# A change to a kernel

A Trainium2 kernel in raw Bass for eight cores. Each change is traced through the code before it is run; then its result is given, and at the end why.

## The inputs

From the reference program:

~~~python
kernel_name = 'mk_recurrent_d1_jaxref_2048_30f04d'
~~~

The reference program's inputs, by name, type and shape, before any split over the cores:

~~~text
L0_attn_x: float32 [8, 2048, 2048]
L0_attn_Wq: float32 [2048, 2048]
L0_attn_Wk: float32 [512, 2048]
L0_attn_Wv: float32 [512, 2048]
L0_attn_Wo: float32 [2048, 2048]
L0_attn_q_norm_w: float32 [128]
L0_attn_k_norm_w: float32 [128]
L0_attn_Wrq: float32 [384, 2048]
L0_attn_Wrk: float32 [384, 2048]
L0_attn_graph_scale: float32 [12]
L0_ffn_gate_w: float32 [5632, 2048]
L0_ffn_up_w: float32 [5632, 2048]
L0_ffn_down_w: float32 [2048, 5632]
L0_ffn_gate_s: float32 [5632]
L0_ffn_up_s: float32 [5632]
L0_ffn_down_s: float32 [2048]
~~~

## The kernel

This version passes the check below. Parts that the changes do not touch are left out, as marked.

~~~python
import numpy as np
import ml_dtypes
from contextlib import ExitStack
import concourse.bass as bass
import concourse.mybir as mybir
from concourse.bass_utils import run_bass_kernel_spmd
F32 = mybir.dt.float32
BF16 = mybir.dt.bfloat16
AF = mybir.ActivationFunctionType
ALU = mybir.AluOpType
AX = mybir.AxisListType
S = 2048
# ... lines 13 to 17 left out
NIC = INTER // 128
# ... lines 19 to 37 left out
NSTEP = NIC
# ... lines 39 to 49 left out
NGO = 4
# ... lines 51 to 113 left out
def build_program():
# ... lines 115 to 145 left out
    with ExitStack() as L0:
# ... lines 147 to 152 left out
        gates_c, ups_c = cf[:, 17:17 + NIC], cf[:, 17 + NIC:17 + 2 * NIC]
        qnw_eff = sbuf("c_qnweff", [128, 1], F32)
        gs_half = sbuf("c_gshalf", [128, 1], F32)
        gsb = sbuf("c_gsb", [128, 12], F32)
        actcst = sbuf("c_actcst", [128, 8], F32)
        lnst = sbuf("st_ln", [128, 4 * 32], F32)
        maxq2 = sbuf("st_maxq2", [128, 64], F32)
        mst = sbuf("st_m", [128, 20], F32)
        mrb = sbuf("st_mrb", [128, 80], F32)
        kv2 = sbuf("st_kv2", [128, 8], F32)
        kvm = sbuf("st_kvm", [128, 4], F32)
        rst = sbuf("st_r", [128, 12], F32)
        rm = sbuf("st_rm", [128, 6], F32)
        rbc = sbuf("st_rbc", [128, 24], F32)
        rb12 = sbuf("st_rb12", [128, 12], F32)
        bneg = sbuf("st_bneg", [128, 64], F32)
        for i, v in enumerate((EPS_LN, EPS_RMS, 1e-30, BMARGIN2)):
            nc.const_aps.register(F32, v, actcst[:, i:i + 1])
        abase = (nc.sbuf_base + 31) // 32 * 32
        arena = sbuf("arena", [128, 204 * KB // 2], BF16)
        at = lambda n, kb, sh, dt: nc.alloc_sbuf_tensor_at(n, sh, dt, offset=abase + kb * KB)
        xn = at("xn", 0, [128, NEC * S], BF16)
        ring = at("ring", 64, [128, NSLOT * PIECE], BF16)
        hfm2 = at("hfm2", 132, [128, 20 * 1024], BF16)
        sg = at("sg", 88, [128, 2 * 1024], F32)
        downs_b = at("downs_b", 88, [128, 2 * 512], F32)
        xs1 = at("xs1", 104, [128, 3 * 4096], BF16)
        xs2 = at("xs2", 176, [128, 2 * 4096], BF16)
        snap = at("snap", 128, [128, 2 * 512], F32)
        snap1 = at("snap1", 172, [128, 512], F32)
        snap2 = at("snap2", 202, [128, 512], F32)
        w52 = [at("w52_0", 192, [128, 2048], BF16), at("w52_1", 96, [128, 2048], BF16)]
        w67 = [at("w67_0", 196, [128, 2048], BF16), at("w67_1", 100, [128, 2048], BF16)]
        w1 = [at("w1_0", 200, [128, 1024], BF16), at("w1_1", 174, [128, 1024], BF16)]
# ... lines 187 to 192 stand in the diff
        bres = [at(f"bres{i}", (76, 104, 108, 112, 116, 120, 124, 176, 180)[i], [128, PIECE], BF16)
                for i in range(9)]
        bstr = at("bstr", 192, [128, NSB * 1024], BF16)
        c21 = at("c21", 202, [128, 512], F32)
        xt = at("xt", 88, [128, 4 * E], F32)
        xnt = at("xnt", 120, [128, 2 * E], BF16)
        vst = [at("vst0", 128, [128, 4 * 512], BF16), at("vst1", 192, [128, 4 * 512], BF16)]
        cosf = at("cosf", 132, [128, S], F32)
        sinf = at("sinf", 140, [128, S], F32)
        usq = at("usq", 148, [128, 2 * 1024], BF16)
        usq2 = at("usq2", 152, [128, 2 * 1024], BF16)
        urs = at("urs", 156, [128, 2 * 1024], F32)
        uln = at("uln", 164, [128, 1024], F32)
        uhat = at("uhat", 168, [128, 2 * 1024], BF16)
        ut1 = at("ut1", 172, [128, 1024], F32)
        ut2 = at("ut2", 200, [128, 1024], F32)
        wvs = at("wvs", 176, [128, 4 * PIECE], BF16)
        uout = at("uout", 192, [128, 4 * 1024], BF16)
        rout = at("rout", 96, [128, 4 * 1024], BF16)
        kvt = at("kvt", 0, [128, 8 * 2048], BF16)
        rkn = at("rkn", 32, [128, 8 * 512], BF16)
        rks = at("rks", 112, [128, 4 * 1024], BF16)
        qg = [at("qg0", 104, [128, 8 * 512], BF16), at("qg1", 96, [128, 8 * 512], BF16)]
        oring = at("oring", 64, [128, NOS * PIECE], BF16)
        rqn = [at("rqn0", 176, [128, 8 * 512], BF16), at("rqn1", 40, [128, 8 * 512], BF16)]
        rqs = [at("rqs0", 120, [128, 4 * 512], BF16), at("rqs1", 48, [128, 4 * 512], BF16)]
        pt = at("pt", 52, [128, 3 * 2048], BF16)
        ob = at("ob", 128, [128, 2 * NH * 512], BF16)
        acc = at("acc", 160, [128, 1024], F32)
        hilo = at("hilo", 200, [128, 2 * 1024], BF16)
        rcp = at("rcp", 164, [128, 2 * 512], F32)
        wtmp = at("wtmp", 168, [128, 2 * 512], F32)
        gws = [at("gw0", 172, [128, 4 * 512], BF16), at("gw1", 124, [128, 4 * 512], BF16)]
        xw = at("xw", 184, [128, NXW * 512], F32)
# ... lines 227 to 233 left out
        with ExitStack() as PC:
            fps = PC.enter_context(nc.psum_tensor("f_ps", [128, 4096], F32))
# ... lines 236 to 252 left out
        rS = [sem(f"rS{i}") for i in range(2)]
        bA = sem("bA"); bO = sem("bO"); bL = sem("bL"); bN = sem("bN"); bD = sem("bD")
        bP = sem("bP"); bB = sem("bB")
        fP = sem("fP"); fA = sem("fA"); fC = sem("fC"); fW = sem("fW"); fX = sem("fX")
        fSi = sem("fSi"); fH = sem("fH"); xnS = sem("xnS"); xnL = sem("xnL")
        fD = sem("fD"); dT = sem("dT"); dV = sem("dV"); gE = sem("gE")
        dA = sem("dA"); dB = sem("dB"); dC = sem("dC"); dO = sem("dO"); wC = sem("wC")
        bresL = [sem(f"bresL_{i}") for i in range(9)]; sL = [sem(f"sL{i}") for i in range(NSB)]
        b11L = [sem(f"b11L{i}") for i in range(NPC)]
        gS = [sem(f"gS{i}") for i in range(NGO)]
        kL = sem("kL"); qL = [sem("qL0"), sem("qL1")]; rL = [sem("rL0"), sem("rL1")]
        eC = sem("eC"); eEx = sem("eEx"); eTr = sem("eTr"); eQ = sem("eQ")
        eSc = sem("eSc"); eRc = sem("eRc"); eNo = sem("eNo")
        eSm = sem("eSm"); eAc = sem("eAc"); eHl = sem("eHl")
        oC = sem("oC"); oL = [sem(f"oL{i}") for i in range(NOS)]; oW = sem("oW"); oT = sem("oT"); oV = sem("oV"); oY = sem("oY")
        wL = [sem(f"wL{i}") for i in range(NXW)]; yS = [sem(f"yS{i}") for i in range(NXW)]
        def ring_ap(i, a, n):
            o = (i % NSLOT) * PIECE + a
            return ring[:, o:o + n]
        def piece_loaded(eng, i):
            skipped = 1 if i >= P_F1 and i % NSLOT in (0, 1) else 0
            eng.wait_ge(ringL[i % NSLOT], 16 * (i // NSLOT + 1 - skipped))
        def piece_source(i):
            if i < P_Q:
                return wk_h, i - P_K
            if i < P_R:
                return wq_h, i - P_Q
            if i < P_F:
                return wr_h, i - P_R
            j = i - (P_F if i < P_F1 else P_F1)
            return (wg_h, wu_h)[j // 2 % 2], j // 4 + NROW * (j % 2)
        def piece_used(eng, i):
            if i < P_F:
                eng.wait_ge(uM, 2 * (i + 1))
            else:
# ... lines 288 to 293 stand in the diff
            eng.wait_ge(oL[i % NOS], 16 * (i // NOS + 1))
        def o_used(eng, i):
            ge, hq = i // 4, i % 4
            if ge >= 12 and ge < 15:
                eng.wait_ge((oT if hq == 3 else oW), (4 if hq == 3 else 12) * ge + 4 * (hq % 3) + 4)
            elif hq == 3:
                eng.wait_ge(oT, 4 * (ge + 1))
            else:
                eng.wait_ge(oW, 3 * (4 * ge + 3) + hq + 1)
        def unit(u):
            if u < NKU:
                return "k", u // 2, u % 2
            if u < NQK:
                return "q", (u - NKU) // 2, u % 2
            return "r", (u - NQK) // 2, u % 2
        def value_slot(t):
            o = t % 4 * 512
            return vst[t % NVS // 4][:, o:o + 512]
        def hidden_home(ic):
            if ic < 8:
                return xn, ic * S + 1024, S
            if ic < NROW:
                return xn, 8 * S + (ic - 8) * 1024, 1024
            j = ic - NROW
            if j < 20:
                return hfm2, j * 1024, 1024
            return xn, 8 * S + (j - 20 + 14) * 1024, 1024
        def hidden(ic, a, n):
            t, o, _ = hidden_home(ic)
            return t[:, o + a:o + a + n]
        def hidden_block(t, i, j):
            h, o, stride = hidden_home(NROW * i + 4 * j)
            return _ap(h, o + 512 * t, [[h.shape[1], 128], [stride, chunks(j)], [1, 512]])
        def b11_home(j):
            h, o, stride = hidden_home(NROW + 4 * j)
# ... lines 329 to 351 left out
                return bres[b22_slot(d, hp // 2)][:, o:o + 512]
            if DOWN[k] == "M2":
                j, cc = hp // 2, hp % 2 * 2 + c
                if d % 2:
                    h, o = b11_home(j)
                    return h[:, o + cc * 1024:o + cc * 1024 + 512]
                return bres[b11_slot(j)][:, cc * 512:(cc + 1) * 512]
            o = down_b(d, k, hp) % 4 * 1024 + c * 512
            return bring[:, o:o + 512]
        def down_bank(d, k, t):
            b = 4 * ((d + k) % 2) + t
            return dps[:, b * 512:(b + 1) * 512]
        def down_pair_used(eng, d, k, hp):
            q = 7 * d + k
            if hp < NHP - 1:
                eng.wait_ge(fD, 10 * q + hp + 1)
            else:
                eng.wait_ge(dT, 4 * (q + 1))
        def b22_loaded(eng, d, j):
            eng.wait_ge(bresL[b22_slot(d, j)], 16 * b22_loads(d))
        def b11_loaded(eng, d, j):
            if d % 2:
                eng.wait_ge(b11L[j], 16 * (d // 2 + 1))
            else:
                eng.wait_ge(bresL[b11_slot(j)], 16 * b11_loads(d, j))
        def stream_loaded(eng, d, k, hp):
            n = down_s(d, k, hp)
            eng.wait_ge(sL[n % NSB], 16 * (n // NSB + 1))
        def c22_tile(t):
            return c22[t // 2][:, t % 2 * 512:(t % 2 + 1) * 512]
        def c11_tile(t):
            return c11[:, t * 512:(t + 1) * 512]
        def keys(kv, j):
            o = (2 * kv + j // 8) * 2048 + j % 8 * 128
            return kvt[:, o:o + 128]
# ... lines 387 to 392 stand in the diff
            half, m = n // NSTEP, n % NSTEP
            i = (P_F, P_F1)[half] + 2 * m
            return i, i + 1
        def step_set(n):
            return n % 2
        def xsum(i):
            return (xs1, xs1, xs1, xs2, xs2)[i][:, (0, 1, 2, 0, 1)[i] * 4096:
                                                ((0, 1, 2, 0, 1)[i] + 1) * 4096]
        def product_weights(n, k, ec):
            pc0, pc1 = step_pieces(n)
            w = step_set(n)
            c = ec * 128
            return {"A11": lambda: ring_ap(pc0, c, 128),
                    "A22": lambda: ring_ap(pc1, 1024 + c, 128),
                    "S1": lambda: w1[w][:, c:c + 128],
                    "S5": lambda: w52[w][:, c:c + 128],
                    "S2": lambda: w52[w][:, 1024 + c:1024 + c + 128],
                    "S6": lambda: w67[w][:, c:c + 128],
                    "S7": lambda: w67[w][:, 1024 + c:1024 + c + 128]}[PRODUCTS[k]]()
        def product_tokens(k, ec):
            name = PRODUCTS[k]
            if name == "S2":
                return xn[:, ec * S:ec * S + 512]
            if name == "S5":
                return xn[:, ec * S + 512:ec * S + 1024]
            i = {"S1": 0, "A11": 1, "A22": 2, "S6": 3, "S7": 4}[name]
            return xsum(i)[:, ec * 512:(ec + 1) * 512]
        def kv_of(h):
            return h // 4
        def load_q(eng, p, half):
            eng.dma_start(
                out=qg[half][:, :],
                in_=_ap(spq_h, (group_of(p) * NH + 8 * half) * 128 * 512,
                        [[512, 128], [128 * 512, 8], [1, 512]]),
            ).then_inc(qL[half], 16)
        def load_rq(eng, p):
            b = p % 2
            g = group_of(p)
            for r in range(4):
                for oc in (1, 2):
                    eng.dma_start(
# ... lines 434 to 437 left out
            for a in range(2):
                for k, src in enumerate((sprq_h, sprks_h)):
                    eng.dma_start(
# ... lines 441 to 443 left out
        with nc.Block("main") as block:
            @block.gpsimd
            def _(gpsimd):
# ... lines 447 to 478 left out
                def load_b22(d, j):
                    half = d // 2
                    if d % 2 == 0 and j == 0:
                        gpsimd.wait_ge(fP, 7 * (NSTEP * half + NSTEP - 1))
                    elif d % 2 == 0:
                        gpsimd.wait_ge(fP, 7 * (NSTEP * half + NSTEP - 1) + (0, 2, 2, 1, 1, 5)[j])
# ... lines 485 to 492 left out
                def load_b11(d, j):
# ... lines 494 to 503 left out
                    else:
                        gpsimd.wait_ge(fP, 7 * NSTEP * (d // 2 + 1))
# ... lines 506 to 509 left out
                def load_stream(d, k):
                    i, h = {"M3": (0, 1), "M7": (1, 0), "M6": (0, 1), "M4": (1, 0)}[DOWN[k]]
                    for hp in range(NHP):
# ... lines 513 to 519 left out
                        else:
                            gpsimd.wait_ge(fP, 7 * (NSTEP * (d // 2) + NSTEP - 1))
# ... lines 522 to 526 left out
                def down_half(half):
                    d = 2 * half
# ... lines 529 to 568 left out
                for i in range(NGO):
                    gpsimd.wait_ge(gS[i], 16 * (64 // NGO))
# ... lines 571 to 578 left out
            def _(sync):
# ... lines 580 to 619 left out
                    elif kind == "q":
                        sync.wait_ge(uO, u + 1)
                        sync.dma_start(
                            out=_ap(spq_h, (2 * hh * NH + oc) * 128 * 512,
                                    [[512, 128], [NH * 128 * 512, 2], [1, 512]]),
                            in_=_ap(uout, (u % 4) * 1024, [[4096, 128], [512, 2], [1, 512]]),
                        ).then_inc(uS[u % 4], 16)
                    else:
                        sync.wait_ge(uH, u + 1)
                        r = u - NQK
                        first = (sprq_h, sprk_h)[oc // 3]
                        sync.dma_start(
                            out=_ap(first, (oc % 3) * 128 * S + hh * 1024, [[S, 128], [1, 1024]]),
                            in_=rout[:, (r % 2) * 2048:(r % 2) * 2048 + 1024],
                        ).then_inc(rS[r % 2], 16)
                        if oc % 3 == 0:
                            second = (sprqu_h, sprks_h)[oc // 3]
                            sync.dma_start(
                                out=_ap(second, hh * 1024, [[S, 128], [1, 1024]]),
                                in_=rout[:, (r % 2) * 2048 + 1024:(r % 2) * 2048 + 2048],
                            ).then_inc(rS[r % 2], 16)
                sync.wait_ge(bA, 1)
                for l in range(4):
                    sync.dma_start(out=_ap(bst_h, l * 6, [[6, 1], [1, 6]]),
                                   in_=rm[32 * l:32 * l + 1, :]).then_inc(bO, 16)
                for l in range(4):
                    sync.dma_start(out=_ap(mst_h, l * 20, [[20, 1], [1, 20]]),
                                   in_=mst[32 * l:32 * l + 1, :]).then_inc(bO, 16)
                sync.wait_ge(bO, 128)
                sync.dma_start(out=mrb[:, :], in_=_ap(mst_h, 0, [[0, 128], [1, 80]])
                               ).then_inc(bL, 16)
                sync.dma_start(out=rbc[:, :], in_=_ap(bst_h, 0, [[0, 128], [1, 24]])
                               ).then_inc(bL, 16)
                def store_g(n):
                    hh, t, e = output_tile(n)
# ... lines 655 to 661 stand in the diff
                        sync.wait_ge(fH, NIC * (d // 2 + 1))
                    else:
                        sync.wait_ge(dO, 16 * d)
                    sync.dma_start(
                        out=downs_b[:, :],
                        in_=_ap(downs_h, d % 2 * 512, [[0, 128], [1024, 2], [1, 512]])
                    ).then_inc(iD, 16)
                def load_x_quadrant(out, t, e):
                    sync.dma_start(
                        out=out,
                        in_=_ap(xnh_h, 8 * e * 1024 + 512 * t,
                                [[NEC * 1024, 128], [1024, 8], [1, 512]]),
                    ).then_inc(xnL, 16)
                def load_relations():
                    for h in range(4):
                        for a in range(2):
                            for k, src in enumerate((sprk_h, sprqu_h)):
                                sync.dma_start(
                                    out=rks[64 * a + 32 * k:64 * a + 32 * k + 32,
                                            h * 1024:(h + 1) * 1024],
                                    in_=_ap(src, 32 * h * S + a * 128,
                                            [[S, 32], [256, 8], [1, 128]]),
                                ).then_inc(kL, 16)
                def load_values():
                    sync.wait_ge(dA, down_a(3, 5, 2) + 1)
                    for h in range(4, NGH):
                        for r in range(4):
                            sync.dma_start(
                                out=rkn[32 * r:32 * r + 32, (h - 4) * 512:(h - 3) * 512],
                                in_=_ap(sprk_h, 32 * h * S + r * 128,
                                        [[S, 32], [512, 4], [1, 128]]),
                            ).then_inc(kL, 16)
                        if h == 7:
                            sync.wait_ge(dA, down_a(3, 5, NPC - 1) + 1)
# ... lines 696 to 706 left out
                sync.wait_ge(fP, 7 * NSTEP)
# ... lines 708 to 752 left out
                for i in range(NGO):
                    sync.wait_ge(gS[i], 16 * (64 // NGO))
# ... lines 755 to 775 left out
            def _(tensor):
# ... lines 777 to 787 left out
                def value(t):
# ... lines 789 to 800 left out
                for t in range(NTT):
                    if t >= VLAG:
                        value(t - VLAG)
                    transposes(t)
                for t in range(NTT - VLAG, NTT):
                    value(t)
# ... lines 807 to 862 left out
                def down_product(d, k):
                    half, q = d // 2, 7 * d + k
                    if DOWN[k] == "M3" and d % 2 == 0:
                        tensor.wait_ge(fH, NIC * (half + 1))
                    for hp in range(NHP):
# ... lines 868 to 874 left out
                        for t in range(4):
                            if hp == 0:
                                if k == 0 and d % 2 == 0:
                                    tensor.wait_ge(fSi, NIC * half + 43 + t // 2)
                                elif k == 0:
                                    tensor.wait_ge(dV, 20 * (d - 1) + 12 + t + 1)
                                elif k == 1 and d % 2 == 0:
                                    tensor.wait_ge(fH, NIC * half + 43 + t // 2)
# ... lines 883 to 898 left out
                for half in range(2):
                    for m in range(NSTEP):
                        n = NSTEP * half + m
                        row, up = n // 2, n % 2
                        for k in range(7):
                            if k == 0:
                                piece_loaded(tensor, step_pieces(n)[0])
                                if m < 2:
                                    tensor.wait_ge(fX, (1, 3)[half])
                                if m >= 2:
                                    tensor.wait_ge((fSi, fH)[up], 2 * row)
                                elif half == 0 and m == 0:
                                    tensor.wait_ge(uH, NUNIT)
                                elif half == 0:
                                    tensor.wait_ge(uX, NPAIR + 12)
                                else:
                                    tensor.wait_ge(dV, 20 + 12 + 4 * up + 4)
                            if k == 1:
                                tensor.wait_ge(fW, 3 * n + 1)
                            if k == 2:
                                tensor.wait_ge(fW, 3 * n + 2)
# ... lines 920 to 925 left out
                            if k == 5:
                                tensor.wait_ge(fW, 3 * n + 3)
# ... lines 928 to 930 left out
                            bank = 4 * up + (2, 0, 3, 1, 2, 0, 3)[k]
                            for ec in range(8):
                                mm = tensor.matmul(
                                    fps[:, bank * 512:(bank + 1) * 512],
# ... lines 935 to 940 left out
                    for d in (2 * half, 2 * half + 1):
# ... lines 942 to 1092 left out
                for e in range(4):
# ... lines 1094 to 1096 left out
                    for hq, t in order:
# ... lines 1098 to 1106 left out
                        bank = 4 * (e % 2) + t
                        project(3, e, t, hq, fin[:, bank * 512:(bank + 1) * 512])
            @block.scalar
            def _(scalar):
                scalar.wait_ge(cst, 1)
                def evac_v(t):
# ... lines 1113 to 1115 left out
                    scalar.copy(value_slot(t), vps[:, (t % 2) * 512:(t % 2 + 1) * 512]).then_inc(vE, 1)
                def evac_t(t):
                    scalar.wait_ge(aT, t + 1)
                    scalar.copy(
# ... lines 1120 to 1143 left out
                    po = (u % 2) * 1024
                    scalar.wait_ge(uM, u + 1)
                    if u >= 2:
                        if u - 2 < NQK:
                            scalar.wait_ge(uSm, u - 1)
                        else:
                            scalar.wait_ge(uNS, NPAIR + u - 1 - NQK)
                    scalar.activation(usq[:, po:po + 1024], ups[:, po:po + 1024],
                                      AF.Square).then_inc(uSq, 1)
                    if kind == "r":
                        continue
                    scalar.wait_ge(uSm, u + 1)
                    scalar.activation(uln[:, :], sps[:, :], AF.Ln, bias=EPS_RMS,
                                      scale=1.0 / 128.0).then_inc(uLn, 1)
                    scalar.drain()
                    if u >= 2:
                        scalar.wait_ge(uH, u - 1)
                    scalar.activation(urs[:, po:po + 1024], uln[:, :], AF.Exp,
                                      scale=-0.5).then_inc(uRs, 1)
                    scalar.wait_ge(uH, u + 1)
                    if u >= 2:
                        scalar.wait_ge(uNS, u // 2)
                    scalar.activation(usq2[:, po:po + 1024], uhat[:, po:po + 1024],
                                      AF.Square).then_inc(uN, 1)
                def bounds():
                    scalar.wait_ge(bD, 1)
                    scalar.activation(maxq2[:, :], maxq2[:, :], AF.Ln, bias=1e-30)
                    scalar.activation(kvm[:, :], kvm[:, :], AF.Ln, bias=1e-30)
                    scalar.wait_ge(bL, 32)
                    scalar.activation(rbc[:, :], rbc[:, :], AF.Ln, bias=1e-30).then_inc(bN, 1)
                    scalar.wait_ge(bP, 1)
                    scalar.activation(maxq2[:, :], maxq2[:, :], AF.Exp, scale=0.5, bias=BMARGIN2)
                    scalar.activation(rb12[:, :], rb12[:, :], AF.Exp, scale=0.5,
                                      bias=BMARGIN2).then_inc(bN, 1)
# ... lines 1178 to 1187 stand in the diff
                def top_gates(d):
                    for t in range(4):
                        gate(16 * d + 12 + t, c11_tile(t))
                def down_copies(d, k):
                    if d % 2 and k == 0:
                        scalar.wait_ge(gE, 16 * d)
                    for t in range(4):
                        scalar.wait_ge(dT, 4 * (7 * d + k) + t + 1)
                        scalar.copy((c11_tile, c22_tile)[k](t), down_bank(d, k, t)).then_inc(dC, 1)
                for half in range(2):
# ... lines 1198 to 1219 stand in the diff
                        if up:
                            continue
                        for a in range(2):
                            ic = row % NROW + NROW * a
                            scalar.wait_ge(fC, 3 * n + a + 2)
                            if row >= 1:
                                scalar.wait_ge(fH, 2 * (row - 1) + a + 1)
                            scalar.activation(
                                sg[:, a * 1024:(a + 1) * 1024],
                                fps[:, 1024 * a:1024 * a + 1024],
                                AF.Silu, scale=gates_c[:, ic:ic + 1]).then_inc(fSi, 1)
                    for d in (2 * half, 2 * half + 1):
                        down_copies(d, 0)
                        if d == 0:
                            bounds()
                        down_copies(d, 1)
                        for t in range(4):
# ... lines 1237 to 1244 stand in the diff
                    p, h = x // 16, x % 16
                    if group_of(p) >= VSUM_G:
                        scalar.wait_ge(eSm, vector_heads_before(p, h) + 1)
                    else:
                        scalar.wait_ge(eQ, quads_before(p, h + 1))
                    if x >= 2:
                        scalar.wait_ge(eNo, x - 1)
                    scalar.activation(rcp[:, so:so + 512], sms[:, :], AF.Ln).then_inc(eSc, 1)
                def inverse_sum(x):
                    so = (x % 2) * 512
                    scalar.drain()
                    scalar.activation(rcp[:, so:so + 512], rcp[:, so:so + 512], AF.Exp,
                                      scale=-1.0).then_inc(eRc, 1)
                scalar.wait_ge(bB, 1)
                k = 0
                last = None
                for p in range(NG):
                    g = group_of(p)
                    for h in range(NH):
                        col = 4 * h + g
                        for i in range(g + 1):
                            for a in range(2):
                                scalar.wait_ge(eC, 2 * k + a + 1)
                                if k >= 3:
                                    scalar.wait_ge(eQ, k - 2)
                                    n = vector_read(k - 3)
                                    if n is not None and a == 0:
                                        scalar.wait_ge(eAc, n + 1)
                                lo, n = 0, 1024
                                if i == g:
                                    lo, n = ((0, 896), (256, 384))[a]
                                scalar.activation(
                                    pt[:, (k % 3) * 2048 + a * 1024:
                                       (k % 3) * 2048 + a * 1024 + n],
# ... lines 1279 to 1289 left out
            def _(vector):
# ... lines 1291 to 1308 left out
                def layer_norm(t):
# ... lines 1310 to 1314 left out
                    vector.tensor_scalar(
                        xnt[:, (t % 2) * E:(t % 2 + 1) * E], xt[:, (t % 4) * E:(t % 4 + 1) * E],
                        lnst[:, o + 24:o + 25], lnst[:, o + 27:o + 28],
                        ALU.subtract, ALU.mult).then_inc(aX, 1)
# ... lines 1319 to 1339 left out
                def first_x_sum(i):
# ... lines 1341 to 1344 left out
                    a, b, op = ((x_part(0, 0), x_part(1, 1), ALU.add),
                                (x_part(1, 0), x_part(1, 1), ALU.subtract),
                                (x_part(0, 1), x_part(0, 0), ALU.subtract),
                                (x_part(0, 0), x_part(1, 0), ALU.add),
                                (x_part(0, 1), x_part(1, 1), ALU.add))[i]
# ... lines 1350 to 1352 left out
                def second_x_sum(i):
                    if i == 0:
                        vector.wait_ge(xnL, 64)
                    a, b, op = ((x_part(0, 0), x_part(1, 0), ALU.add),
                                (x_sum_out(3), x_part(1, 0), ALU.subtract),
                                (x_sum_out(4), x_part(0, 0), ALU.subtract),
                                (x_part(0, 0), x_sum_out(3), ALU.add),
                                (x_sum_out(4), x_part(1, 0), ALU.add))[i]
                    if i >= 3:
                        vector.drain()
                    v = vector.tensor_tensor(x_sum_out(i), a, b, op)
                    if i == 4:
                        v.then_inc(fX, 1)
                def weight_sums(n):
                    pc0, pc1 = step_pieces(n)
                    w = step_set(n)
                    piece_loaded(vector, pc0)
                    piece_loaded(vector, pc1)
                    if n == 1:
                        for i in range(2):
                            vector.wait_ge(rS[i], 16 * 8)
                    if n in (NSTEP, NSTEP + 1):
                        vector.wait_ge(fP, 7 * NSTEP)
                    elif n >= 2:
                        vector.wait_ge(fP, 7 * (n - 1))
                    if n == NSTEP + 1:
                        vector.wait_ge(gE, 32)
                    o0, o1 = (pc0 % NSLOT) * PIECE, (pc1 % NSLOT) * PIECE
                    vector.tensor_tensor(w1[w][:, :], ring[:, o0:o0 + 1024],
                                         ring[:, o1 + 1024:o1 + 2048], ALU.add).then_inc(fW, 1)
                    rows = [[NSLOT * PIECE, 128], [o1 - o0, 2], [1, 1024]]
                    vector.tensor_tensor(
                        _ap(w52[w], 0, [[2048, 128], [1024, 2], [1, 1024]]),
                        _ap(ring, o0, rows), _ap(ring, o0 + 1024, rows),
                        ALU.add).then_inc(fW, 1)
                    vector.tensor_tensor(w67[w][:, :], ring[:, o1:o1 + 2048],
                                         ring[:, o0:o0 + 2048], ALU.subtract).then_inc(fW, 1)
# ... lines 1390 to 1396 stand in the diff
                        vector.drain()
                        vector.scalar_tensor_tensor(
                            hidden(ic, 0, 1024), fps[:, 2048 + 1024 * a:3072 + 1024 * a],
# ... lines 1400 to 1420 stand in the diff
                    vector.wait_ge(fP, 7 * n + 7)
                    vector.tensor_tensor(bank(3), bank(3), snap2[:, :], ALU.add).then_inc(fC, 1)
                    if up:
                        hidden_rows(1)
                vector.wait_ge(csL, 32)
                for u in range(NUNIT):
                    kind, oc, hh = unit(u)
                    po = (u % 2) * 1024
                    if u % 2 == 0 and 2 <= u <= NQK:
                        pair_max(u // 2 - 1)
                    if NQK + 1 <= u < NUNIT - 1:
                        relation_max(u - 1)
                    pv = ups[:, po:po + 1024]
                    if kind == "r":
                        r = u - NQK
                        ro = (r % 2) * 2048
                        vector.wait_ge(uSq, u + 1)
                        if r >= 2:
                            vector.wait_ge(rS[r % 2], 16 * r_stores(r - 2))
                        if oc % 3 == 0:
                            if oc < 3:
                                vector.tensor_copy(rout[:, ro + 1024:ro + 2048], pv)
                            else:
                                vector.tensor_scalar(rout[:, ro + 1024:ro + 2048], pv,
                                                     gs_half[:, 0:1], None, ALU.mult)
                        if oc < 3:
                            gc = gs_half[:, 0:1] if oc == 0 else gs_cols[:, oc:oc + 1]
                            vector.tensor_scalar(rout[:, ro:ro + 1024], pv, gc, None,
                                                 ALU.mult).then_inc(uH, 1)
                        else:
                            vector.tensor_copy(rout[:, ro:ro + 1024], pv).then_inc(uH, 1)
                        if r < 5:
                            first_x_sum(r)
                        continue
# ... lines 1455 to 1474 left out
                    vector.tensor_tensor(uout[:, (u % 4) * 1024:(u % 4 + 1) * 1024],
                                         ut1[:, :], ut2[:, :], ALU.add).then_inc(uO, 1)
# ... lines 1477 to 1500 left out
                def bound_products():
                    vector.wait_ge(bN, 1)
                    vector.tensor_tensor(
                        _ap(maxq2, 0, [[64, 128], [16, 4], [1, 16]]),
                        _ap(maxq2, 0, [[64, 128], [16, 4], [1, 16]]),
                        _ap(kvm, 0, [[4, 128], [1, 4], [0, 16]]), ALU.add)
                    vector.tensor_tensor(
                        _ap(rb12, 0, [[12, 128], [1, 4], [4, 3]]),
                        _ap(rbc, 0, [[24, 128], [6, 4], [1, 3]]),
                        _ap(rbc, 3, [[24, 128], [6, 4], [1, 3]]), ALU.add).then_inc(bP, 1)
                def bounds():
# ... lines 1512 to 1515 left out
                    vector.scalar_tensor_tensor(
# ... lines 1517 to 1519 left out
                        ALU.mult, ALU.subtract).then_inc(bB, 1)
                def a_sum(d, k, j):
                    n = down_a(d, k, j)
                    if d % 2 == 0 and k == 0 and j < 3:
                        vector.wait_ge(fP, 7 * (NSTEP * (d // 2) + NSTEP - 2 + j // 2))
# ... lines 1525 to 1528 left out
                    (t0, i0), (t1, i1), op = {
                        "M5": ((0, 0), (0, 1), ALU.add), "M7": ((0, 1), (1, 1), ALU.subtract),
                        "M1": ((0, 0), (1, 1), ALU.add), "M2": ((1, 0), (1, 1), ALU.add),
                        "M6": ((1, 0), (0, 0), ALU.subtract)}[DOWN[k]]
# ... lines 1533 to 1535 left out
                def b_sum(d, k, hp):
                    n, j = down_b(d, k, hp), hp // 2
                    if d % 2 == 0 and k == 1 and hp < 4:
                        vector.wait_ge(fP, 7 * NSTEP * (d // 2 + 1))
# ... lines 1540 to 1551 left out
                    if DOWN[k] == "M3":
                        v = vector.tensor_tensor(out, stream_rows(d, k, hp, 2), b22_rows(d, hp, 2),
                                                 ALU.subtract)
                    elif DOWN[k] == "M7":
                        v = vector.tensor_tensor(out, stream_rows(d, k, hp, 2), b22_rows(d, hp, 2),
                                                 ALU.add)
                    elif DOWN[k] == "M1":
                        v = vector.tensor_tensor(out, b11_rows(d, hp, 2), b22_rows(d, hp, 2),
                                                 ALU.add)
                    elif DOWN[k] == "M6":
                        v = vector.tensor_tensor(out, b11_rows(d, hp, 2), stream_rows(d, k, hp, 2),
                                                 ALU.add)
                    else:
                        v = vector.tensor_tensor(out, stream_rows(d, k, hp, 2), b11_rows(d, hp, 2),
                                                 ALU.subtract)
                    v.then_inc(dB, 1)
                def down_combine(d, k, t):
                    bank, s5, s3 = down_bank(d, k, t), c11_tile(t), c22_tile(t)
                    lo, hi = downs_b[:, 0:512], downs_b[:, 512:1024]
                    if DOWN[k] == "M3":
                        out = c12[:, t % 2 * 512:(t % 2 + 1) * 512]
                        vector.wait_ge(dC, 8 * d + 4 + t + 1)
                        if t >= 2:
                            vector.wait_ge(gE, 16 * d + t - 1)
                        if t == 0:
                            vector.wait_ge(iD, 16 * (d + 1))
                        vector.tensor_tensor(out, s3, s5, ALU.add)
# ... lines 1579 to 1585 left out
                    if DOWN[k] == "M7":
                        vector.tensor_tensor(s5, bank, s5, ALU.subtract).then_inc(dV, 1)
                    elif DOWN[k] == "M1":
                        vector.tensor_tensor(s5, bank, s5, ALU.add)
                        vector.tensor_tensor(s3, bank, s3, ALU.add).then_inc(dV, 1)
                    elif DOWN[k] == "M6":
                        vector.tensor_tensor(s3, bank, s3, ALU.add).then_inc(dV, 1)
                        vector.tensor_tensor(s5, s5, lo, ALU.mult)
                    elif DOWN[k] == "M2":
                        vector.tensor_tensor(s3, s3, bank, ALU.subtract)
                        vector.drain()
                        vector.tensor_tensor(s3, s3, hi, ALU.mult).then_inc(dO, 1)
                    else:
                        vector.tensor_tensor(c21[:, :], bank, lo, ALU.mult).then_inc(dV, 1)
                        vector.drain()
                        vector.tensor_tensor(s3, c21[:, :], s3, ALU.add).then_inc(dO, 1)
                        vector.tensor_tensor(s5, c21[:, :], s5, ALU.add).then_inc(dO, 1)
                def keep_m2(d, t):
                    vector.wait_ge(gE, 16 * d + 4 + t + 1)
# ... lines 1605 to 1628 left out
                for half in range(2):
                    for m in range(NSTEP):
                        if m + 1 < NSTEP:
                            weight_sums(NSTEP * half + m + 1)
                        else:
                            a_sum(2 * half, 0, 0)
                            a_sum(2 * half, 0, 1)
                        combine(NSTEP * half + m)
                    down_step(2 * half)
                    down_step(2 * half + 1)
                    if half == 0:
                        weight_sums(NSTEP)
                    for t in range(4):
                        down_combine(2 * half + 1, 6, t)
                def add_quad(k, i):
                    po = (k % 3) * 2048
                    if i == 0:
                        vector.wait_ge(eEx, 2 * k + 2)
                        vector.drain()
                        vector.tensor_tensor(acc[:, :], pt[:, po:po + 1024],
                                             pt[:, po + 1024:po + 2048],
                                             ALU.add).then_inc(eAc, 1)
                        return
                    for a in range(2):
                        vector.wait_ge(eEx, 2 * k + a + 1)
                        vector.drain()
                        v = vector.tensor_tensor(
                            acc[:, :], acc[:, :],
                            pt[:, po + a * 1024:po + (a + 1) * 1024], ALU.add)
                    v.then_inc(eAc, 1)
                def split_sum(p, h):
# ... lines 1660 to 1663 left out
                    vector.tensor_tensor(acc[:, 0:512], acc[:, 0:512], acc[:, 512:1024], ALU.add)
# ... lines 1665 to 1669 left out
                    vector.tensor_tensor(hilo[:, ho + 512:ho + 1024], acc[:, 0:512],
                                         hilo[:, ho:ho + 512], ALU.subtract).then_inc(eHl, 1)
                def normalise(x):
# ... lines 1673 to 1676 left out
                    if x == 0:
                        vector.wait_ge(gE, 64)
# ... lines 1679 to 1682 left out
                def output(i, acc):
# ... lines 1684 to 1690 left out
                    vector.tensor_tensor(
                        xw[:, s * 512:(s + 1) * 512],
                        wtmp[:, (i % 2) * 512:(i % 2 + 1) * 512],
                        xw[:, s * 512:(s + 1) * 512], ALU.add).then_inc(oY, 1)
# ... lines 1695 to 1722 left out
                for n in range(48, 64):
                    bank = 4 * (n // 4 % 2) + n % 4
                    output(n, fin[:, bank * 512:(bank + 1) * 512])
# ... lines 1726 to 1779 left out
~~~

## The check

Each version is built for the chip and then run in the instruction-level simulator with its race detector on. The run must end, and the outputs must be finite and agree with the reference within bounds. A version can fail by a data race, a semaphore race, a deadlock, NaN or inf, wrong values, a read of memory that it has not written, or a refusal by the build. The simulator fills memory that was never written with NaN and refuses most reads of bytes that still belong to an earlier tile. The race detector takes semaphore waits and drains, with what follows from them, as order. Queue order serves between TensorE's matmuls and transposes, except in the row-tile case below; on another engine it does not order a compute instruction's write after an earlier compute instruction's read, whatever the distance. It also counts as data races, when nothing orders them, two engines on one PSUM bank and 32-partition quadrant, reads included; two matmuls from different row tiles of one tiling mode into one bank and quadrant; and two Pool instructions in which different Q7 cores both read or both write the same 16 partitions, the cores being counted from each operand's start partition. A wait on an engine's compute instruction covers its earlier compute instructions. Most reads of SBUF or PSUM bytes last written under another tensor's name are refused, padding included.

## Change 1, to the kernel above

~~~diff
--- before.py
+++ after.py
@@ -187,6 +187,9 @@
         aring = at("aring", 64, [128, 3 * 2048], BF16)
         bring = at("bring", 80, [128, 4 * 1024], BF16)
         gout = at("gout", 92, [128, NGO * 512], BF16)
+        gtop = {1: at("gtop1", 164, [128, 4 * 512], BF16), 3: at("gtop3", 188, [128, 4 * 512], BF16)}
+        snap_in = at("snap_in", 156, [128, 2 * 512], F32)
+        snap1_in = at("snap1_in", 160, [128, 512], F32)
         c11 = at("c11", 96, [128, 4 * 512], F32)
         c22 = [at("c22_0", 128, [128, 2 * 512], F32), at("c22_1", 172, [128, 2 * 512], F32)]
         c12 = at("c12", 184, [128, 2 * 512], F32)
@@ -288,6 +291,7 @@
                 half = 0 if i < P_F1 else 1
                 j = i - (P_F1 if half else P_F)
                 eng.wait_ge(fP, 7 * (NSTEP * half + j // 2) + 5)
+                eng.wait_ge(fW, 3 * (NSTEP * half + j // 2) + 3)
         def o_slot(i):
             return (i % NOS) * PIECE
         def o_loaded(eng, i):
@@ -387,6 +391,13 @@
         def values(kv, j):
             o = j // 2 * 2048 + 1024 + j % 2 * 512 + kv * 128
             return kvt[:, o:o + 128]
+        def gate_home(n):
+            d, r = n // 16, n % 16
+            if d % 2 and r >= 12:
+                return gtop[d][:, (r - 12) * 512:(r - 11) * 512]
+            return gout[:, n % NGO * 512:(n % NGO + 1) * 512]
+        def snaps(n):
+            return (snap_in, snap1_in) if n == NSTEP else (snap, snap1)
         def gate_slot(s):
             return gws[s // 4][:, s % 4 * 512:(s % 4 + 1) * 512]
         def step_pieces(n):
@@ -655,7 +666,7 @@
                     sync.wait_ge(gE, n + 1)
                     sync.dma_start(
                         out=_ap(spg_h, (hh * 8 + t) * 128 * E + e * 512, [[E, 128], [1, 512]]),
-                        in_=gout[:, (n % NGO) * 512:(n % NGO + 1) * 512],
+                        in_=gate_home(n),
                     ).then_inc(gS[n % NGO], 16)
                 def load_downs(d):
                     if d % 2 == 0:
@@ -1178,10 +1189,9 @@
                 def gate(n, value):
                     d, r = n // 16, n % 16
                     scalar.wait_ge(dO, n + 1 if r < 8 else 16 * d + 9 + r % 4 * 2 + r // 12)
-                    if n >= NGO:
+                    if n >= NGO and not (d % 2 and r >= 12):
                         scalar.wait_ge(gS[n % NGO], 16 * (n // NGO))
-                    scalar.activation(gout[:, (n % NGO) * 512:(n % NGO + 1) * 512],
-                                      value, AF.Silu).then_inc(gE, 1)
+                    scalar.activation(gate_home(n), value, AF.Silu).then_inc(gE, 1)
                 def left_gates(d):
                     for t in range(4):
                         gate(16 * d + 8 + t, c22_tile(t))
@@ -1198,22 +1208,22 @@
                     for m in range(NSTEP):
                         n = NSTEP * half + m
                         row, up = n // 2, n % 2
-                        if half == 1 and m == 0:
-                            scalar.wait_ge(gE, 28)
+                        mid, low = snaps(n)
                         scalar.wait_ge(fP, 7 * n + 1)
                         if n >= 1:
                             scalar.wait_ge(fC, 3 * n - 2)
-                        scalar.copy(snap[:, 0:512], fps[:, 2048 * up + 1024:2048 * up + 1536]
+                        scalar.copy(mid[:, 0:512], fps[:, 2048 * up + 1024:2048 * up + 1536]
                                     ).then_inc(fA, 1)
                         scalar.wait_ge(fP, 7 * n + 2)
                         if n >= 1:
                             scalar.wait_ge(fC, 3 * n - 1)
-                        scalar.copy(snap1[:, :], fps[:, 2048 * up:2048 * up + 512]
+                        scalar.copy(low[:, :], fps[:, 2048 * up:2048 * up + 512]
                                     ).then_inc(fA, 1)
                         scalar.wait_ge(fP, 7 * n + 3)
-                        scalar.copy(snap[:, 512:1024], fps[:, 2048 * up + 1536:2048 * up + 2048]
+                        scalar.copy(mid[:, 512:1024], fps[:, 2048 * up + 1536:2048 * up + 2048]
                                     ).then_inc(fA, 1)
                         if half == 1 and m == 0:
+                            left_gates(1)
                             top_gates(1)
                             for i in range(NGO):
                                 scalar.wait_ge(gS[i], 16 * (32 // NGO))
@@ -1237,8 +1247,8 @@
                             gate(16 * d + t, c12[:, t % 2 * 512:(t % 2 + 1) * 512])
                         for t in range(4):
                             gate(16 * d + 4 + t, c22_tile(t))
-                        left_gates(d)
                         if d != 1:
+                            left_gates(d)
                             top_gates(d)
                 def log_sum(x):
                     so = (x % 2) * 512
@@ -1390,7 +1400,8 @@
                 def combine(n):
                     row, up = n // 2, n % 2
                     bank = lambda b: fps[:, 2048 * up + b * 512:2048 * up + (b + 1) * 512]
-                    p1, q1 = snap[:, 0:512], snap[:, 512:1024]
+                    mid, low = snaps(n)
+                    p1, q1 = mid[:, 0:512], mid[:, 512:1024]
                     def hidden_rows(a):
                         ic = row % NROW + NROW * a
                         vector.wait_ge(fSi, 2 * row + a + 1)
@@ -1400,21 +1411,21 @@
                             ups_c[:, ic:ic + 1], sg[:, a * 1024:(a + 1) * 1024],
                             ALU.mult, ALU.mult).then_inc(fH, 1)
                     vector.wait_ge(fA, 3 * n + 2)
-                    vector.tensor_tensor(snap2[:, :], snap1[:, :], p1, ALU.add)
+                    vector.tensor_tensor(snap2[:, :], low[:, :], p1, ALU.add)
                     vector.wait_ge(fA, 3 * n + 3)
                     vector.drain()
                     vector.tensor_tensor(snap2[:, :], snap2[:, :], q1, ALU.subtract)
                     vector.wait_ge(fP, 7 * n + 4)
-                    vector.tensor_tensor(snap1[:, :], snap1[:, :], bank(1), ALU.subtract)
+                    vector.tensor_tensor(low[:, :], low[:, :], bank(1), ALU.subtract)
                     vector.wait_ge(fP, 7 * n + 5)
                     vector.drain()
-                    vector.tensor_tensor(snap1[:, :], snap1[:, :], bank(2), ALU.add)
+                    vector.tensor_tensor(low[:, :], low[:, :], bank(2), ALU.add)
                     vector.drain()
                     vector.tensor_tensor(fps[:, 2048 * up + 512:2048 * up + 1536],
                                          fps[:, 2048 * up + 512:2048 * up + 1536],
-                                         snap[:, :], ALU.add).then_inc(fC, 1)
+                                         mid[:, :], ALU.add).then_inc(fC, 1)
                     vector.wait_ge(fP, 7 * n + 6)
-                    vector.tensor_tensor(bank(0), snap1[:, :], bank(0),
+                    vector.tensor_tensor(bank(0), low[:, :], bank(0),
                                          ALU.subtract).then_inc(fC, 1)
                     if up:
                         hidden_rows(0)
~~~

### Trace

1. The diff, hunk by hunk.
- New buffers: `gtop1` at 164 KB, `gtop3` at 188, `snap_in` at 156, `snap1_in` at 160.
- `piece_used` gains a wait on `fW`.
- `gate_home` and `snaps` are new helpers.
- `store_g` reads `gate_home(n)`.
- `gate` drops its `gS` wait for top gates of odd d and writes `gate_home(n)`.
- At half 1, m = 0, the scalar queue loses `wait_ge(gE, 28)`, copies into `snaps(n)`, and then runs `left_gates(1)` before `top_gates(1)`.
- The end of the d loop skips `left_gates` for d = 1.
- `combine` uses `mid` and `low`.

2. Sizes. `gtop` is 4*512*2 B = 4 KB: `gtop1` 164–168, `gtop3` 188–192. `snap_in` is 156–160 and `snap1_in` 160–162. `hfm2` is 132–172 with 2 KB per chunk, so `snap_in` covers j = 12, 13, `snap1_in` j = 14, and `gtop1` j = 16, 17. `gtop3` covers the last 4 KB of `xs2` (176–192), lies above `c12` (184–188) and below `bstr` (192), and overlaps `xw`. All lie inside the 204 KB arena, so there is no growth.

3. Can `snap_in` be written while `hfm2` is still in use? The first write follows `scalar.wait_ge(fP, 7 * n + 1)` at n = NSTEP. TensorE reaches that product only after down steps 0 and 1, and a wait on its instruction covers its earlier ones. The vector `a_sum` and `b_sum` reads, and the DMA loads into the odd-d b11 homes, feed those down products and are waited on before them. Old reads and writes are therefore ordered before both `snap_in` and the later `gtop1`.

4. Can half 1 overwrite these areas too early? `hidden_rows(1)` writes j = 12 at row%NROW = 12, long after n = NSTEP. Vector read-then-write on one engine still needs a wait or an explicit drain. The `snap_in` read in `combine(NSTEP)` increments `fC`, and the last `low` read increments `fC` too. Scalar waits `fC` 3n+a+2 before the SiLU that raises `fSi`, and `hidden_rows` waits `fSi`. For `gtop1`, scalar waits every `gS[i]` ≥ 16*8 = 128 directly after `top_gates(1)`, before any half-1 `fSi`. The stores have left `gtop1` by then. The hidden chunks are rewritten at full 1024 width before they are read under `hfm2`, so the name rule holds.

5. Does dropping `gE` 28 expose `snap` or `snap1`? `snap` is `c22_0` (128–132) and `snap1` lies in `c22_1` (172–174). Step NSTEP no longer writes them. Step NSTEP+1 does, after the left gates read c22 on the same scalar engine, so queue order alone is not enough. Its copy waits `fC` ≥ 3(NSTEP+1)-2 = 3*NSTEP+1, the first increment of `combine(NSTEP)`. Vector runs `weight_sums(NSTEP + 1)` before that, which has `vector.wait_ge(gE, 32)`. All gates of d = 1 are thus complete, and the chain holds. The `snap1` copy waits `fC` 3*NSTEP+2, later still.

6. Vector side of n = NSTEP: `combine` takes `mid` and `low` from the same `snaps(n)`. Each read follows `fA` 3n+2 or 3n+3, and scalar's second copy fills `low` before `fA` 3n+2. The `mid` operand is 1024 fp32 wide, matching banks 1 and 2. Only one input tensor is in PSUM, as before, so the VectorE one-PSUM-input rule that the Trainium skill states on its PSUM page is kept.

7. Does the later `left_gates(1)` make a cycle? Gates 24..27 wait `dO` 25, 27, 29, 31; gates 28..31 wait 26, 28, 30, 32. `down_combine(1,6,t)` raises these after `weight_sums(NSTEP)` and before `weight_sums(NSTEP+1)`. Scalar now reaches them after `fP` 7*NSTEP+3. TensorE's products 0..2 there need `fX` 3, `dV` 36, and `fW` 3*NSTEP+1 and +2. `weight_sums(NSTEP)` supplies the last two before vector waits `gE` 32, and its printed wait is only `fP` 7*NSTEP. `keep_m2` for d = 1 needs `gE` at most 24, which gates 20..23 still give in half 0. No cycle appears in the printed lines.

8. Could sync block instead? If sync stored gates 24..27 before loading the x quadrants that `fX` 3 needs, the move would lock: the store waits for a gate, the gate for the product, the product for x. Lines 708–752, which hold that order, are left out. The `top_gates(1)` gates already ran after these three products, so the x loads had to precede store 28; whether they precede store 24 is not shown. It remains a risk rather than a finding.

9. `gS` without the per-slot wait: stores 24 and 28 may both be in flight on `gS[0]`. The Trainium skill's DMA page warns that a partial-count wait can pass early when two DMAs share a semaphore. The wait for 112 was gate 28's own and is gone. Gate 24's wait for 96 precedes the issue of store 24. The next wait, 128, is the full sum of all stores issued, because store 32 needs gate 32, which follows that wait. For d = 3 the next waits are 256, again the total. No ambiguous wait is printed.

10. `gtop3`: gates 60..63 wait `dO` values that depend on TensorE's down products, so half 1's `xs2` token reads are finished. `sync` and `gpsimd` wait `gS` 256 before the attention phase, which covers the store reads. The `xw` load lines are left out; if they follow those waits, 188–192 is free.

11. `piece_used`: for a ring piece of step n it adds `fW` ≥ 3n+3. `weight_sums(n)` needs only pieces of step n and `fP` of earlier steps, while the waiting load fills later pieces. At n = 0 the value is 3, at a middle n = 20 it is 63, and at the last half-0 step it is 3*NSTEP, raised before that step's `combine`. The wait adds order and closes no loop.

12. Weighing: the riskiest new access is scalar's first `snap` write at n = NSTEP+1 over c22, closed by `vector.wait_ge(gE, 32)` ahead of `combine(NSTEP)`. `gtop1` in `hfm2` is closed by the `gS` waits of 128. The residual risks are the unseen sync order, which would give a deadlock, and the unseen `xw` loads, which would give a race. The forecast from the printed lines is a pass.

Verdict before the run: it passes the check (chance of passing: 73 in 100).

### Result

The version passed the check. It also gave the right result on a Trainium2 chip.

## Why change 1 passed

A near version failed with a data race:

~~~text
RaceCondition: Single-core race (core 0)
WRITE(ring_44) without proper synchronization with prior op READ(ring_44) which is DVE instruction #1120, but this WRITE is only synchronized with DVE instructions through #1119. The current op is SDMA packets on SWDGE queue 0 (qPoolDynamic) engines 0,1,2,3,4,5,6,7,8,9,10,11,12,13,14,15 (#296 on engine 0).
Prior Instruction I-23121 : DVE TensorTensor out=[dt.bfloat16@w67_0_55_set:[[2048, 128], [1, 2048]]] in=[dt.bfloat16@ring_44_set+6144:[[12288, 128], [1, 2048]], dt.bfloat16@ring_44_set+4096:[[12288, 128], [1, 2048]]] op=AluOpType.subtract  update:S[fW]++1
[cut]
~~~

From that version to this one:

~~~diff
--- before.py
+++ after.py
@@ -292,4 +292,5 @@
                 j = i - (P_F1 if half else P_F)
                 eng.wait_ge(fP, 7 * (NSTEP * half + j // 2) + 5)
+                eng.wait_ge(fW, 3 * (NSTEP * half + j // 2) + 3)
         def o_slot(i):
             return (i % NOS) * PIECE
~~~

The easiest place to break is the reuse of a weight ring slot. The last sum of a step, `vector.tensor_tensor(w67[w][:, :], ring[:, o1:o1 + 2048],`, reads both pieces, but TensorE waits for it only at `if k == 5:` with `tensor.wait_ge(fW, 3 * n + 3)`. The load's `fP` wait, `+ 5`, covers products 0 to 4, and at n = NSTEP it orders by itself only the first two sums.

The near version lacks `eng.wait_ge(fW, 3 * (NSTEP * half + j // 2) + 3)`. Its message names exactly that pair: the DVE subtract #1120 into `w67_0`, updating `fW`, and a Pool-queue DMA write of `ring` ordered only through #1119.

The old kernel had the same `fP` wait. For n inside a half, `fC` 3n-2 follows `weight_sums(n)` on Vector, and the scalar copies wait for it. At n = NSTEP that count precedes `weight_sums(NSTEP)`. There the scalar queue had already run `left_gates(1)`: gate 27 needs `dO` 31, raised after that sum. The TensorE wait on `fA` that would carry this on is left out. This change moves `left_gates(1)` behind the scalar copies; step NSTEP is likely the failing one. The rule is the check's: a write needs a semaphore or drain, or what follows from them, after a compute instruction's earlier read.

The trace in hindsight. The forecast was right, but its reasons miss the main risk. Step 5 followed the removed `gE` 28 only to `snap` and `snap1`, and step 11 took the new `fW` wait as extra order, not as the line that keeps the `w67` read ahead of the ring load. Step 11 is false in "needs only pieces of step n and `fP` of earlier steps": `weight_sums` also waits `rS` at n = 1 and `gE` 32 at NSTEP+1. Step 7 is false in "its printed wait is only `fP` 7*NSTEP": `weight_sums(NSTEP)` first calls `piece_loaded` for both pieces, which waits on `ringL`, and TensorE's product 0 waits for its piece too, which the step's list leaves out. Steps 3, 8 and 10 rested partly on left-out lines; the pass settles the doubts about sync order and the `xw` loads in the simulator. The chip run gave the right result.

To carry over. When a change removes or moves a wait, list every read on other engines that it ordered indirectly, including the last reader of each reused ring slot, and check that each reuse wait covers all readers, not only the matmuls.
